# A change to a kernel

A Trainium2 kernel in raw Bass. Each change is traced through the code before it is run; then its result is given, and at the end why.

## The inputs

From the reference program:

~~~python
kernel_name = 'mk_seq_preln_d4_jaxref_r8_49b393'
~~~

The reference program's inputs, by name, type and shape:

~~~text
L0_attn_x: float32 [2, 512, 256]
L0_attn_Wq: float32 [256, 2048]
L0_attn_bq: float32 [2048]
L0_attn_Wk: float32 [256, 2048]
L0_attn_bk: float32 [2048]
L0_attn_Wv: float32 [256, 2048]
L0_attn_bv: float32 [2048]
L0_attn_Wo: float32 [2048, 256]
L0_attn_bo: float32 [256]
L0_ffn_router: float32 [256, 8]
L0_ffn_w_up_gate: float32 [8, 256, 352]
L0_ffn_w_down: float32 [8, 176, 256]
L0_ffn_shared_w_up_gate: float32 [256, 1408]
L0_ffn_shared_w_down: float32 [704, 256]
L1_attn_ln1_w: float32 [256]
L1_attn_ln1_b: float32 [256]
L1_attn_ln2_w: float32 [256]
L1_attn_ln2_b: float32 [256]
L1_attn_time_decay: float32 [256]
L1_attn_time_first: float32 [256]
L1_attn_tmk: float32 [256]
L1_attn_tmv: float32 [256]
L1_attn_tmr: float32 [256]
L1_attn_Wk: float32 [256, 256]
L1_attn_Wv: float32 [256, 256]
L1_attn_Wr: float32 [256, 256]
L1_attn_Wo: float32 [256, 256]
L1_attn_cmk: float32 [256]
L1_attn_cmr: float32 [256]
L1_attn_Wck: float32 [1024, 256]
L1_attn_Wcv: float32 [256, 1024]
L1_attn_Wcr: float32 [256, 256]
L1_ffn_wg: float32 [256, 8]
L1_ffn_fc1_w: float32 [8, 256, 1024]
L1_ffn_fc1_b: float32 [8, 1024]
L1_ffn_fc2_w: float32 [8, 1024, 256]
L1_ffn_fc2_b: float32 [8, 256]
L2_attn_norm_w: float32 [256]
L2_attn_in_proj_w: float32 [1024, 256]
L2_attn_conv_w: float32 [512, 1, 4]
L2_attn_conv_b: float32 [512]
L2_attn_x_proj_w: float32 [33, 512]
L2_attn_dt_w: float32 [512, 1]
L2_attn_dt_b: float32 [512]
L2_attn_A_log: float32 [512, 16]
L2_attn_D_param: float32 [512]
L2_attn_out_proj_w: float32 [256, 512]
L2_ffn_w_gate_up: float32 [2048, 256]
L2_ffn_w_proj: float32 [256, 1024]
L3_attn_wq: float32 [256, 256]
L3_attn_wk: float32 [256, 64]
L3_attn_wv: float32 [256, 64]
L3_attn_wo: float32 [256, 256]
L3_ffn_Wr: float32 [16, 256]
L3_ffn_bias: float32 [16]
L3_ffn_Wg: float32 [16, 256, 128]
L3_ffn_Wu: float32 [16, 256, 128]
L3_ffn_Wd: float32 [16, 128, 256]
L3_ffn_sWg: float32 [256, 128]
L3_ffn_sWu: float32 [256, 128]
L3_ffn_sWd: float32 [128, 256]
~~~

## The kernel

This version passes the check below. Parts that the changes do not touch are left out, as marked.

~~~python
from contextlib import ExitStack
import concourse.bass as bass
from concourse import mybir
import numpy as np
F32 = mybir.dt.float32
F32R = mybir.dt.float32r
BF16 = mybir.dt.bfloat16
U32 = mybir.dt.uint32
ALU = mybir.AluOpType
ACT = mybir.ActivationFunctionType
AX = mybir.AxisListType
P = 128
BATCH, SEQ, DM = 2, 512, 256
TOK = BATCH * SEQ
TT = TOK // P
KT = DM // P
ST = SEQ // P
# ... lines 18 to 35 left out
def build(nc, t, out):
    ctx = ExitStack()
    with ctx:
# ... lines 39 to 42 left out
        psum = ctx.enter_context(nc.psum_tensor("psum", [P, 8, 512], F32))
        bank = [psum[:, i, :] for i in range(8)]
# ... lines 45 to 62 left out
        ident_bf = sb("ident_bf", [P, P], BF16)
# ... lines 64 to 72 left out
        before = sb("before", [P, P], BF16)
        ones_bf = sb("ones_bf", [P, P], BF16)
# ... lines 75 to 86 left out
        s_x = sem("x_loaded")
# ... lines 88 to 90 left out
        s_var = sem("ln_variance_ready")
        s_rstd = sem("ln_rstd_ready")
        s_norm = sem("ln_tile_normalised")
# ... lines 94 to 131 left out
        s_res = sem("residual_added")
        ADDED = {"a0": 4, "m1": 8, "f1": 12, "m2": 16, "f2": 20, "a3": 24, "f3": 28}
# ... lines 134 to 153 left out
        def routing(g, w, wo_, ranks):
# ... lines 155 to 160 left out
            g.first = w.take(f"{name}_first", [P, TT, routed])
# ... lines 162 to 166 left out
            g.s_router, g.s_logits, g.s_diff, g.s_exp, g.s_chosen, g.s_count, g.s_weight = routing_sems
            g.turn = routings.next() + 1
        def gated(name, routed, shared, hidden, wo_, before_=None):
# ... lines 170 to 174 left out
            def parted(what, shape):
                at = wo_.at
                return (wo_.take(f"{name}_{what}", shape), w.take(f"{name}_{what}_high", shape, F32R),
                        nc.alloc_sbuf_tensor_at(f"{name}_{what}_low", shape, F32R, offset=at))
# ... lines 179 to 185 left out
            g.s_w, g.s_gu, g.s_silu, g.s_h, g.s_turn, g.s_hT, g.s_acc, g.s_res = gated_sems
# ... lines 187 to 199 left out
        for name, n in (("L1_attn_ln1_w", 2), ("L1_attn_ln1_b", 2), ("L1_attn_ln2_w", 2), ("L1_attn_ln2_b", 2),
# ... lines 201 to 203 left out
            ROWS_B[name] = sum(n_ for _, n_ in ROWS_B.values()), n
# ... lines 205 to 245 left out
        LOADED = {"m1": 16 * 7, "m2": 16 * 12, "a3": 16 * 16, "f3_router": 16 * 18}
# ... lines 247 to 250 left out
        s_mix = sem("m1_mix_ready")
        s_kvr_mm = sem("m1_kvr_product")
        s_kvr = sem("m1_kvr_ready")
        s_arg = sem("m1_exponent_ready")
        s_ex = sem("m1_exp_ready")
        s_y1 = sem("m1_recurrence_ready")
        s_o1_mm = sem("m1_out_product")
        s_x1 = sem("m1_mixed_ready")
# ... lines 259 to 268 left out
        ex = Gated()
        ex.name, ex.routed, ex.experts = "f1", EXPERTS1, EXPERTS1
        w, wo_ = work.fresh(), w_odd.fresh()
        routing(ex, w, wo_, 2)
# ... lines 273 to 292 left out
        ROWS_OF = ((0, 1), (1, 2), (2, 4), (4, 8))
# ... lines 294 to 459 left out
        s_high3 = sem("a3_high_part_ready")
        s_low3 = sem("a3_low_part_ready")
# ... lines 462 to 475 left out
        for c, (tile_, b) in enumerate(((0, 0), (None, 0), (0, 1), (None, 1), (1, 0), (1, 1))):
            toks = slice(b * SEQ, (b + 1) * SEQ)
            if tile_ is None:
# ... lines 479 to 538 left out
        def _(sp):
            sp.dma_start(x[:], t["L0_attn_x"].rearrange("b (j p) d -> p (b j) d", p=P)).then_inc(s_x, 16)
# ... lines 541 to 585 left out
            sp.wait_ge(ffn0.s_res, 4)
            sp.dma_start(ex.router[:], t["L1_ffn_wg"].rearrange("(k p) e -> p k e", p=P)).then_inc(ex.s_router, 16)
# ... lines 588 to 591 left out
            def load_rows(c):
                first, end = ROWS_OF[c]
                sp.dma_start(rows_in[:, first:end], slot_rows[first * CAP1:end * CAP1, :].rearrange("(e h p) d -> p e h d", p=P, h=CT)
# ... lines 595 to 605 left out
            sp.wait_ge(s_res, ADDED["m1"])
            sp.wait_ge(s_zeros, 1)
            sp.dma_start(slot_rows.rearrange("(p s) d -> p s d", p=P), taken[:, 0, 0:1, :].broadcast_to([P, 2 * TT, DM])
                         ).then_inc(s_cleared, 16)
            load_ternary(0)
            sp.dma_start(fc2_b[:], t["L1_ffn_fc2_b"].rearrange("(a e) d -> a e d", a=1).broadcast_to([P, EXPERTS1, DM])).then_inc(s_rows_b, 16)
# ... lines 612 to 640 left out
            for N in range(2 * STATE):
# ... lines 642 to 644 left out
                sp.dma_start(c_wide[N % 2][:], c_rows[n:n + 1, :].broadcast_to([P, TOK])).then_inc(s_cw[N % 2], 16)
# ... lines 646 to 690 left out
            for s, (e, b, m) in enumerate(g.steps):
                if m is not None:
                    if m >= WB:
                        sp.wait_ge(s_wh_mul, g.step0 + s - WB + 1)
                    sp.dma_start(g.share[m % WB][:], share_rows[e:e + 1, b * SEQ:(b + 1) * SEQ].broadcast_to([P, SEQ])
                                 ).then_inc(s_wb[m % WB], 16)
            for c in range(4):
                sp.wait_ge(s_res, ADDED["f3"] - 3 + c)
# ... lines 699 to 701 left out
        def _(pool):
# ... lines 703 to 714 left out
            ch.step(pool.tensor_copy(ident_bf[:], ident[:]))
            ch.step(pool.memset(ones_bf[:], 1.0))
# ... lines 717 to 720 left out
            ch.step(pool.affine_select(before[:], ones_bf[:], pattern=[[1, P]], base=0, channel_multiplier=-1,
# ... lines 722 to 726 left out
            def ln_rstd(n):
                pool.wait_ge(s_var, n + 1)
                pool.tensor_tensor(rstd[:], var_eps[:], half_neg[:], ALU.pow).then_inc(s_rstd, 1)
            def put_tokens():
                pool.wait_ge(s_cleared, 16)
                pool.wait_ge(s_norm, TT * 6)
                pool.wait_ge(ex.s_weight, ex.turn)
# ... lines 734 to 762 left out
            def spread_and_states():
                pool.wait_ge(s_norm, TT * 8)
# ... lines 765 to 785 left out
            def clear_stacks():
                pool.wait_ge(s_o5_mm, 4)
                pool.wait_ge(s_norm, TT * 9)
# ... lines 789 to 803 left out
            def clear_v():
                pool.wait_ge(s_res, ADDED["f2"])
                ch.step(pool.memset(v_all3[:], 0.0))
                ch.sync()
                pool.memset(v_all3[:, :, :, DH3:DH3 + 1], 1.0).then_inc(s_clear3, 1)
            def low_parts(g):
                for n, (value, high, low) in enumerate(to_split(g)):
                    pool.wait_ge(s_g_high, g.pieces0 + n + 1)
                    pool.tensor_tensor(low, value, high.bitcast(F32), ALU.subtract).then_inc(s_g_low, 1)
            pool.wait_ge(s_const, 1)
            ln_rstd(0)
            for n in range(1, LNS):
                ln_rstd(n)
                if n == 1:
                    low_parts(ffn0)
                if n == 5:
                    put_tokens()
                    take_outputs()
                if n == 7:
                    spread_and_states()
                if n == 8:
                    clear_stacks()
                    sum_squares()
                if n == 9:
                    clear_v()
                if n == 4:
                    pool.wait_ge(s_x1, 4)
                    pool.wait_ge(s_mix, 10)
                    for j in range(TT - 1):
                        ch.step(pool.tensor_tensor(x[:, j], x[:, j], xn[:, j], ALU.add))
                    ch.sync()
                    pool.tensor_tensor(x[:, TT - 1], x[:, TT - 1], xn[:, TT - 1], ALU.add).then_inc(s_sum, 1)
        @block.tensor
        def _(pe):
            def ln_turn(n, src, m=None):
                for b in range(BATCH):
                    for k in range(KT):
                        for j in range(ST):
                            if k == 0:
                                pe.wait_ge(s_norm, TT * n + b * ST + j + 1)
# ... lines 844 to 852 stand in the diff
                    pe.wait_ge(s_wkv0[u], 32 * i + 32)
                for k in range(KT):
                    mm = pe.matmul(bank[1][:], wkv0[u][:, 0, k, :], xnT[:, k, b * SEQ:(b + 1) * SEQ],
                                   start=(k == 0), stop=(k == KT - 1))
                mm.then_inc(s_k_mm, 1)
                pe.wait_ge(s_v, n)
                for j in range(ST):
                    for k in range(KT):
                        s0 = b * SEQ + j * P
                        mm = pe.matmul(bank[2][:, j * P:(j + 1) * P], xnT[:, k, s0:s0 + P], wkv0[u][:, 1, k, :],
                                       start=(k == 0), stop=(k == KT - 1))
                mm.then_inc(s_v_mm, 1)
            def scores(n):
                pe.wait_ge(s_q, n + 1)
                pe.wait_ge(s_k, n + 1)
                for j in (3, 2, 0, 1):
                    if j == 1 and not early(n, 1):
                        pe.wait_ge(s_pT1, n)
                    o = bank[3 + T_AT[j] // 512][:, T_AT[j] % 512:T_AT[j] % 512 + (j + 1) * P]
                    pe.matmul(o, qT[:, j * P:(j + 1) * P], kT[:, 0:(j + 1) * P], start=True, stop=False)
                    mm = pe.matmul(o[:, j * P:(j + 1) * P], ident_bf[:], mask_bf[:], start=False, stop=True)
                    if j != 2:
                        mm.then_inc(s_sc, 1)
            def turned_at(at):
                return (bank[0], bank[7], bank[5][:, 256:])[at // 512][:, at % 512:at % 512 + P]
            def turn_prob(n):
                pe.wait_ge(s_prob, n + 1)
                for i in (0, 1, 3, 2):
                    for j in range(i, ST):
                        at = S_AT[i] + (j - i) * P
                        mm = pe.transpose(turned_at(at),
                                          prob[:, T_AT[j] + i * P:T_AT[j] + (i + 1) * P], ident[:])
                    if i != 1:
                        mm.then_inc(s_pT_mm, 1)
            def attend(n, b):
                pe.wait_ge(s_v, n + 1)
# ... lines 889 to 940 left out
            def open_sums(c):
                pe.matmul(bank[c], ones_bf[0:1, :], zero_row[:], start=True, stop=True)
            def route(g, n, bias=None):
                pe.wait_ge(s_xT0, 2 * n + 2)
                pe.wait_ge(s_xT1, 2 * n + 2)
                pe.wait_ge(g.s_router, 16 * g.turn)
                for j in range(TT):
                    if bias is not None:
                        pe.matmul(bank[7][:, j * g.routed:(j + 1) * g.routed], ones_row[:], bias[:], start=True, stop=False)
                    for k in range(KT):
                        mm = pe.matmul(bank[7][:, j * g.routed:(j + 1) * g.routed], xnT[:, k, j * P:(j + 1) * P],
                                       g.router[:, k, :], start=(k == 0 and bias is None), stop=(k == KT - 1))
                mm.then_inc(g.s_logits, 1)
            def count_before(g):
                n = g.ranks * TT * g.routed
                pe.wait_ge(g.s_chosen, g.turn)
                pe.matmul(bank[7][:, 0:n], before[:], g.chosen[:, 0].rearrange("p j e -> p (j e)"), start=True, stop=False)
                pe.matmul(bank[7][:, 0:n], ones_bf[:], g.chosen[:, 1].rearrange("p j e -> p (j e)"),
                          start=False, stop=True).then_inc(g.s_count, 1)
            def wide_up(g, s):
                e, b, _ = g.steps[s]
# ... lines 962 to 969 left out
            def wide_down(g, s):
                e, b, _ = g.steps[s]
# ... lines 972 to 976 left out
            def gated_layer(g):
                steps = (g.pairs + g.single) * ST
                pe.wait_ge(g.s_weight, g.turn)
# ... lines 980 to 999 left out
                def turn(half, q, j, s):
# ... lines 1001 to 1014 left out
                def stage(what, half, q, j, back):
                    a = at(half, q, j, back)
                    if a is not None:
                        what(*a, g.steps0 + a[0] * steps + a[1] * ST + a[2])
                def step(half, q, j):
                    stage(gate_up, half, q, j, 0)
                    stage(turn, half, q, j, 1)
                    stage(down, half, q, j, 2)
                for half in range(2):
                    if half:
                        pe.wait_ge(g.s_res, 2 * g.half0 + 2)
# ... lines 1026 to 1034 left out
                        for j in range(ST):
                            step(half, g.pairs, j)
                    last, end = g.pairs + g.single - 1, g.steps0 + (half + 1) * steps
                    turn(half, last, ST - 1, end - 1)
                    down(half, last, ST - 2, end - 2)
                    down(half, last, ST - 1, end - 1)
            wt = Count()
            def turn_weights(jobs):
                for dst, blocks in jobs:
                    n = wt.next()
                    if n >= 4:
                        pe.wait_ge(s_wt, n - 3)
                    for c, src in enumerate(blocks):
                        o = bank[(0, 1, 4, 5)[n % 4]][:, c * P:(c + 1) * P]
                        if src.dtype == BF16:
                            mm = pe.matmul(o, src, ident_bf[:], start=True, stop=True)
                        else:
                            mm = pe.transpose(o, src, ident[:])
                    mm.then_inc(s_wt_mm, 1)
            def feature_major(wT, src, banks, m_n, done):
                for m in range(m_n):
                    for b in range(BATCH):
                        for k in range(KT):
                            mm = pe.matmul(bank[banks + m * BATCH + b], wT[:, k, m * P:(m + 1) * P],
                                           src[:, k, b * SEQ:(b + 1) * SEQ], start=(k == 0), stop=(k == KT - 1))
                        mm.then_inc(done, 1)
            def token_major(wT, src, banks, k_n, done):
                for j in range(TT):
                    for k in range(k_n):
                        mm = pe.matmul(bank[banks + j // 2][:, (j % 2) * DM:(j % 2 + 1) * DM], src[:, k, j * P:(j + 1) * P],
                                       wT[:, k, :], start=(k == 0), stop=(k == k_n - 1))
                    if j % 2:
                        mm.then_inc(done, 1)
            def recurrence1():
                pe.wait_ge(s_rows_b, 16 * len(ROWS_B))
                pe.wait_ge(ffn0.s_res, 4)
                pe.transpose(bank[7][:, 0:40], rows_b[:], ident[0:40, 0:40]).then_inc(s_cols_mm, 1)
# ... lines 1072 to 1078 stand in the diff
                feature_major(wT1["Wv"], xv, 4, KT, s_kvr_mm)
# ... lines 1080 to 1088 stand in the diff
                for m in range(MT):
                    for b in range(BATCH):
                        n = m * BATCH + b
                        if n >= 4:
                            pe.wait_ge(s_relu, n - 3)
                        for k in range(KT):
                            mm = pe.matmul(bank[4 + n % 4], wT1["Wck"][:, k, m * P:(m + 1) * P],
                                           ck[:, k, b * SEQ:(b + 1) * SEQ], start=(k == 0), stop=(k == KT - 1))
                        mm.then_inc(s_hid_mm, 1)
                pe.wait_ge(s_hid, MT * BATCH)
                token_major(wT1["Wcv"], hh, 4, MT, s_kv_mm)
            def experts1():
                def turn_slots(e):
                    c = (0, 1, 2, 2, 3, 3, 3, 3)[e]
                    pe.wait_ge(s_rows_in[c % 2], 16 * (c // 2) + 16)
                    if e:
                        pe.wait_ge(s_slots, e)
                    for k in range(KT):
                        for h in range(CT):
                            mm = pe.transpose(bank[4][:, k * CAP1 + h * P:k * CAP1 + (h + 1) * P],
                                              rows_in[:, e, h, k * P:(k + 1) * P], ident[:])
                    mm.then_inc(s_slots_mm, 1)
                def hidden(e):
                    pe.wait_ge(s_fc1[e % 2], FC1_0 + 16 * (e // 2) + 16)
                    pe.wait_ge(s_slots, e + 1)
                    for c in range(4):
                        if 4 * e + c >= 2:
                            pe.wait_ge(s_gelu, 4 * e + c - 1)
                        for m in range(2):
                            for k in range(KT):
                                mm = pe.matmul(bank[5 + c % 2][:, m * CAP1:(m + 1) * CAP1],
                                               fc1[e % 2][:, k, (2 * c + m) * P:(2 * c + m + 1) * P],
                                               slots[e % 2][:, k, :], start=(k == 0), stop=(k == KT - 1))
                        mm.then_inc(s_fc1_mm, 1)
                def outputs(e):
                    pe.wait_ge(s_fc2[e % 2], FC2_0 + 16 * (e // 2) + 16)
                    pe.wait_ge(s_gelu, 4 * e + 4)
                    if e >= 2:
                        pe.wait_ge(s_eo, e - 1)
                    for h in range(CT):
                        for m in range(MT):
# ... lines 1130 to 1135 stand in the diff
                    if e + 1 < EXPERTS1:
                        turn_slots(e + 1)
                    if e:
                        outputs(e - 1)
                outputs(EXPERTS1 - 1)
            def state_space2():
                pe.wait_ge(s_res, ADDED["f1"])
                pe.wait_ge(s_w1, LOADED["m2"])
                turn_weights(turns2)
                for c in range(CT2):
# ... lines 1146 to 1151 stand in the diff
                pe.wait_ge(s_xpT, 1)
                def project(m, banks, done):
                    for b in range(BATCH):
                        for k in range(KT):
                            mm = pe.matmul(bank[banks + b], inT[:, k, m * P:(m + 1) * P], xnT[:, k, b * SEQ:(b + 1) * SEQ],
                                           start=(k == 0), stop=(k == KT - 1))
                    mm.then_inc(done, 1)
                for c in range(CT2):
                    if c >= 2:
                        pe.wait_ge(s_in, c - 1)
                    project(c, 4 + 2 * (c % 2), s_in_mm)
                for c in range(CT2):
                    pe.wait_ge(s_u, c + 1)
                    for b in range(BATCH):
                        src = u2[:, c, b * SEQ:(b + 1) * SEQ]
                        pe.matmul(bank[2 + b], dtT[:, c, :], src, start=(c == 0), stop=(c == CT2 - 1))
                        mm = pe.matmul(bank[b][0:96], bcT[:, c].rearrange("p r n -> p (r n)"), src,
                                       start=(c == 0), stop=(c == CT2 - 1))
                mm.then_inc(s_ssm_mm, 1)
                def spread(N, n, c):
                    if not early(N, 1):
                        pe.wait_ge(s_scan, 2 * N + c - 1)
                    for b in range(BATCH):
                        mm = pe.matmul(bank[4 + 2 * c + b], select[:, bass.ds(n, 1), :].rearrange("p a c -> p (a c)"),
                                       bc2[:, b * SEQ:(b + 1) * SEQ], start=True, stop=True)
                    mm.then_inc(s_B_mm, 1)
                def add_state(N, c):
                    pe.wait_ge(s_hc, 2 * N + c + 1)
                    for b in range(BATCH):
                        mm = pe.matmul(bank[2 * c + b], ident[:], hc2[c][:, b, :], start=False, stop=True,
                                       skip_group_check=True)
                    mm.then_inc(s_y_mm, 1)
                pe.wait_ge(s_const, 2)
                pe.wait_ge(s_bc, 2)
                for half in range(2):
                    if half:
                        pe.wait_ge(s_y5, 2)
                        pe.wait_ge(s_sz, 2)
                    for c in range(4):
                        open_sums(c)
                    for c in range(2):
                        spread(STATE * half, 0, c)
                    with pe.Fori(0, STATE - 1) as n:
                        for c in range(2):
                            spread(STATE * half + n + 1, n + 1, c)
                            add_state(STATE * half + n, c)
                    for c in range(2):
                        add_state(STATE * half + STATE - 1, c)
                    pe.wait_ge(s_scan, 2 * STATE * (half + 1))
                    for c in range(2):
                        project(CT2 + 2 * half + c, 4 + 2 * c, s_z_mm)
                pe.wait_ge(s_y5, 4)
                token_major(outT, u2, 0, CT2, s_o5_mm)
            def ternary2():
                pe.wait_ge(s_tern, 3)
                pe.wait_ge(s_y5, 4)
                pe.wait_ge(s_sz, 4)
# ... lines 1209 to 1214 stand in the diff
                    open_sums(c)
                def gate_up(n):
                    b, m = n // MT, n % MT
                    if n >= 2:
                        pe.wait_ge(s_h6, n - 1)
                    for half in range(2):
                        for k in range(KT):
                            for part in (x_hi, x_lo):
                                mm = pe.matmul(bank[4 + 2 * (n % 2) + half], guT[:, k, (half * MT + m) * P:(half * MT + m + 1) * P],
                                               part[:, k, b * SEQ:(b + 1) * SEQ], start=(k == 0 and part is x_hi),
                                               stop=(k == KT - 1 and part is x_lo))
                    mm.then_inc(s_gu6_mm, 1)
                def down(n):
                    b, m = n // MT, n % MT
                    for part, ready in ((h_hi, s_hhi), (h_lo, s_hlo)):
                        pe.wait_ge(ready, n + 1)
                        for j in range(ST):
                            mm = pe.matmul(bank[2 * b + j // 2][:, (j % 2) * DM:(j % 2 + 1) * DM], part[n % 2][:, j * P:(j + 1) * P],
                                           prT[:, m, :], start=False, stop=True, skip_group_check=True)
                    mm.then_inc(s_down6, 1)
                for n in range(BATCH * MT + 1):
                    if n < BATCH * MT:
                        gate_up(n)
                    if n:
                        down(n - 1)
                pe.wait_ge(s_ssq, BATCH * MT)
                for j in range(TT):
# ... lines 1242 to 1248 stand in the diff
                    if n < 4:
                        pe.wait_ge(s_xT0, 9 + b)
                        pe.wait_ge(s_xT1, 9 + b)
                    else:
                        pe.wait_ge(s_low3, n - 3)
                    for k in range(KT):
                        mm = pe.matmul(bank[bank_][0:rows], wT[k], xnT[:, k, b * SEQ:(b + 1) * SEQ], start=(k == 0), stop=(k == KT - 1))
                    mm.then_inc(s_qk3_mm, 1)
                wq = [[wq3[:, k, c * P:(c + 1) * P] for k in range(KT)] for c in range(KT)]
                wk = [wk3[:, k, :] for k in range(KT)]
                project(0, wq[0], P, 0, 4)
                project(1, wk, GROUPS3 * DH3, 0, 5)
                project(2, wq[0], P, 1, 6)
                project(3, wk, GROUPS3 * DH3, 1, 7)
                project(4, wq[1], P, 0, 4)
                project(5, wq[1], P, 1, 5)
                pe.wait_ge(s_low3, 3)
                for j in range(TT):
                    for k in range(KT):
                        mm = pe.matmul(bank[6][:, j * 64:(j + 1) * 64], xnT[:, k, j * P:(j + 1) * P], wv3[:, k, :],
                                       start=(k == 0), stop=(k == KT - 1))
                mm.then_inc(s_qk3_mm, 1)
                def scores(n, i):
                    t_, heads, diagonal = MAX_JOBS3[i]
                    at, u, wide, s0 = NJ3 * n + i, n % STACKS3, P if diagonal else t_ * P, t_ * P if diagonal else 0
                    if i == 0:
                        pe.wait_ge(s_stack3[u], STACK3 * (n // STACKS3 + 1))
                    if at >= 3:
                        pe.wait_ge(s_max3, at - 2)
                    o = bank[SCORES3[at % 3]][:, 0:len(heads) * wide].rearrange("p (h c) -> p h c", h=len(heads))
                    mm = pe.matmul(o, q_stack3[u][0:96, t_ * P:(t_ + 1) * P], k_stack3[u][0:96, heads[0]:heads[-1] + 1, s0:s0 + wide],
                                   start=True, stop=not diagonal)
                    if diagonal:
                        mm = pe.matmul(o, ident_bf[:], mask_bf[:].unsqueeze(1).broadcast_to([P, len(heads), P]),
                                       start=False, stop=True)
                    mm.then_inc(s_sc3, 1)
# ... lines 1285 to 1291 left out
                def turned_scores(n, i):
                    t_, heads = JOBS3[i]
                    at, u, wide, s0 = NJ3 * n + i, n % STACKS3, (t_ + 1) * P, (ST - 1 - t_) * P
                    if i == 0:
                        pe.wait_ge(s_mrow3, n + 1)
                        if n == 0:
                            pe.wait_ge(s_low3, 6)
                    if at >= 3:
                        pe.wait_ge(s_exp3, at - 2)
                    o = bank[TURNED3[at % 3]][:, 0:len(heads) * wide].rearrange("p (h c) -> p h c", h=len(heads))
                    for h, j in enumerate(heads):
                        pe.matmul(o[:, h], k_stack3[u][:, j, s0:s0 + P], q_stack3[u][:, s0:], start=(h == 0), stop=False,
                                  skip_group_check=True)
                    pe.matmul(o[:, :, 0:P], ident_bf[:], maskT_bf[:].unsqueeze(1).broadcast_to([P, len(heads), P]),
                              start=False, stop=True, skip_group_check=True).then_inc(s_scT3, 1)
                def attend(n, s):
                    g, b = n // BATCH, n % BATCH
                    if s == 0:
                        if n == 0:
                            pe.wait_ge(s_low3, 7)
                        else:
                            pe.wait_ge(s_pvT3, n)
                        pe.wait_ge(s_exp3, NJ3 * (n + 1))
                    for j in range(REP3):
                        job = next(i for i, (t_, heads) in enumerate(JOBS3) if t_ == ST - 1 - s and j in heads)
                        wide = (ST - s) * P
                        at = PROB3[job] + JOBS3[job][1].index(j) * wide
                        mm = pe.matmul(bank[6][32 * j:32 * j + 32, s * P:], v_all3[:, b * ST + s, g, :],
                                       probT3[n % 2][:, at:at + wide], start=(s == 0), stop=(s == ST - 1), tile_position=(0, 32 * j),
                                       skip_group_check=True)
                    if s == ST - 1:
                        mm.then_inc(s_pv3, 1)
                def turn_back(n):
                    pe.wait_ge(s_pvT3, n + 1)
                    if n + 2 < UNITS3:
                        pe.wait_ge(s_mrow3, n + 3)
                    if n >= 1:
                        pe.wait_ge(s_o3, n)
# ... lines 1330 to 1335 stand in the diff
                        turn_max(0)
                for n in range(UNITS3 + 2):
                    ahead, now, done, back = n + 1 < UNITS3, n < UNITS3, 1 <= n <= UNITS3, n >= 2
                    for i in range(NJ3):
                        at = NJ3 * (n + 1) + LEAD3 + i
                        if at < NJ3 * UNITS3:
                            scores(at // NJ3, at % NJ3)
                        if ahead and i == NJ3 - 2:
                            turn_max(n + 1)
                        if now:
                            turned_scores(n, i)
                        if i == 1 and back:
                            turn_back(n - 2)
                        if i in (3, 6) and done:
                            attend(n - 1, i // 3 - 1)
                    if done:
                        attend(n - 1, 2)
                        attend(n - 1, 3)
                pe.wait_ge(s_o3, UNITS3)
                for b in range(BATCH):
                    for k in range(KT):
                        for j in range(ST):
                            mm = pe.transpose(bank[2 * b + k][:, j * P:(j + 1) * P], o3[:, b * ST + j, k * P:(k + 1) * P], ident[:])
                        mm.then_inc(s_oT3_mm, 1)
                pe.wait_ge(s_oT3, 4)
                token_major(wo3, o3T, 4, KT, s_wo3_mm)
            def experts3():
                g = ffn3
                pe.wait_ge(s_res, ADDED["a3"])
                pe.wait_ge(s_w1, LOADED["f3_router"])
# ... lines 1366 to 1371 stand in the diff
                pe.wait_ge(g.s_router, 16 * g.turn)
                for b in range(BATCH):
                    for k in range(KT):
                        mm = pe.matmul(bank[6 + b][0:EXPERTS3], g.router[:, k, :], xnT[:, k, b * SEQ:(b + 1) * SEQ],
                                       start=(k == 0), stop=(k == KT - 1))
                mm.then_inc(g.s_logits, 1)
                pe.wait_ge(s_xhi, 9)
                pe.wait_ge(s_xlo, 9)
                wide_up(g, 0)
                pe.wait_ge(s_cols, 2 + BATCH)
                for j in range(TT):
                    mm = pe.transpose(bank[3][:, j * EXPERTS3:(j + 1) * EXPERTS3], logitsT[:, j * P:(j + 1) * P],
                                      ident[0:EXPERTS3, 0:EXPERTS3])
                mm.then_inc(g.s_count, 1)
                wide_up(g, 1)
                for c in range(2):
                    open_sums(c)
                wide_down(g, 0)
                wide_up(g, 2)
                pe.wait_ge(g.s_weight, g.turn)
                for j in range(TT):
                    mm = pe.transpose(bank[2 + j // ST][0:EXPERTS3, (j % ST) * P:(j % ST + 1) * P], g.tmp[2][:, j, :], ident[:])
                mm.then_inc(s_cols_mm, 1)
                pe.wait_ge(s_cols, 3 + BATCH)
                for c in range(2, 4):
                    open_sums(c)
                wide_down(g, 1)
                for s in range(3, len(g.steps)):
# ... lines 1400 to 1411 stand in the diff
            experts1()
            state_space2()
            ternary2()
            attention3()
            experts3()
        @block.scalar
        def _(act):
            def ln_copy(m):
                for b in range(BATCH):
                    act.wait_ge(s_turn, KT * BATCH * m + KT * b + 1)
                    act.copy(xnT[:, 0, b * SEQ:(b + 1) * SEQ], bank[2 * b][:]).then_inc(s_xT0, 1)
            ln_copy(0)
            with act.Fori(0, HEADS0 // 2) as i:
                for u in range(2):
                    for b in range(BATCH):
                        n = 4 * i + 2 * u + b
                        act.wait_ge(s_v_mm, n + 1)
                        act.copy(v0[:, b], bank[2][:].rearrange("p (j d) -> p j d", j=ST)).then_inc(s_v, 1)
                        for r, j in enumerate((3, 2, 0, 1)):
                            if j != 0:
                                act.wait_ge(s_nmax, 3 * n + min(r, 2) + 1)
                            act.activation(prob[:, T_AT[j]:T_AT[j] + (j + 1) * P],
                                           bank[3 + T_AT[j] // 512][:, T_AT[j] % 512:T_AT[j] % 512 + (j + 1) * P],
                                           ACT.Exp, bias=nmax[:, j:j + 1], accum_out=rsum[:, j:j + 1]).then_inc(s_exp, 1)
                        act.wait_ge(s_pT_mm, 3 * n + 1)
                        act.copy(probT[:, 0:512], bank[0][:]).then_inc(s_pT0, 1)
            def high_parts(g, m):
                act.wait_ge(g.s_w, 16 * g.loads)
                if g.half0:
                    act.wait_ge(s_oT3_mm, 4)
                else:
                    act.wait_ge(s_wo_mm, 4)
                for value, high, low in to_split(g):
                    act.copy(high, value).then_inc(s_g_high, 1)
                ln_copy(m)
                plain = 2 * (6 if g.half0 else 2)
# ... lines 1448 to 1450 left out
            def gated_layer(g):
# ... lines 1452 to 1460 left out
                def turned(s, odd, q=None):
                    n = P if q is not None and g.single else len(g.rows) * P
# ... lines 1463 to 1466 left out
            act.wait_ge(ffn0.s_diff, ffn0.turn)
# ... lines 1468 to 1481 left out
            def recurrence1():
# ... lines 1483 to 1486 left out
                for n, dst in enumerate((kk, vv, sr)):
                    for m in range(KT):
# ... lines 1489 to 1491 left out
                        if n < 2:
                            act.copy(o, src).then_inc(s_kvr, 1)
                        else:
                            act.activation(o, src, ACT.Sigmoid).then_inc(s_kvr, 1)
                for m in range(KT):
                    for c in range(4):
                        act.wait_ge(s_arg, 4 * m + c + 1)
                        act.activation(tm[c][:], tm[c][:], ACT.Exp).then_inc(s_ex, 1)
# ... lines 1500 to 1508 left out
            def experts1():
                ln_copy(4)
                act.wait_ge(ex.s_diff, ex.turn)
                act.activation(ex.small[1][:], ex.small[0][:], ACT.Exp).then_inc(ex.s_exp, 1)
# ... lines 1513 to 1621 left out
            def experts3():
                g = ffn3
                act.wait_ge(s_res, ADDED["a3"])
# ... lines 1625 to 1635 left out
                act.wait_ge(g.s_logits, g.turn)
                for b in range(BATCH):
                    act.activation(logitsT[:, b * SEQ:(b + 1) * SEQ], bank[6 + b][0:EXPERTS3], ACT.Identity, bias=bias_col[:]).then_inc(s_cols, 1)
                for s in range(len(g.steps)):
# ... lines 1640 to 1642 left out
                    if s == 0:
                        act.wait_ge(g.s_diff, g.turn)
# ... lines 1645 to 1647 left out
        def _(dve):
# ... lines 1649 to 1651 left out
            def layernorm(n, src, dst, done=None, first=1, per=1):
                for j in range(TT):
                    if done is not None and j % 2 == 0:
                        dve.wait_ge(done, first + per * (j // 2))
                    ln_stats(src, j)
                normalise(n, src, dst)
            def normalise(n, src, dst):
# ... lines 1659 to 1662 left out
                dve.tensor_scalar(var_eps[:], meanvar[:, :, 1], LN_EPS, None, ALU.add).then_inc(s_var, 1)
                dve.wait_ge(s_rstd, n + 1)
                for j in range(TT):
                    dve.tensor_scalar(dst[:, j, :], src[:, j, :], meanvar[:, j, 0:1], rstd[:, j:j + 1],
                                      ALU.subtract, ALU.mult).then_inc(s_norm, 1)
# ... lines 1668 to 1671 left out
            dve.wait_ge(s_x, 16)
# ... lines 1673 to 1725 left out
            def add_residual(n):
                for c in range(4):
                    o = x[:, 2 * c:2 * c + 2, :]
                    dve.wait_ge(s_wo_mm, c + 1)
                    dve.tensor_tensor(o, o, bank[c][:].rearrange("p (j d) -> p j d", j=2), ALU.add).then_inc(s_res, 1)
            add_residual(0)
            def pick_two(g):
# ... lines 1733 to 1740 left out
                no = expert_no[:, 0:g.routed].unsqueeze(1).broadcast_to([P, TT, g.routed])
                for c, o in enumerate((g.first, g.second)):
                    ch.step(dve.tensor_tensor(o[:], no, g.top_f[:, :, c:c + 1].broadcast_to([P, TT, g.routed]), ALU.is_equal))
                ch.sync()
            def wide(small, g):
                return small[:].unsqueeze(2).broadcast_to([P, TT, g.routed])
            def choose(g, positions=True):
                dve.wait_ge(g.s_logits, g.turn)
# ... lines 1749 to 1752 left out
                if positions:
                    if g.ranks == 1:
                        ch.step(dve.tensor_tensor(g.chosen[:, 0], g.first[:], g.second[:], ALU.add))
                    else:
                        ch.step(dve.tensor_copy(g.chosen[:, 0, 0:TT], g.first[:]))
# ... lines 1758 to 1761 left out
                    for e in range(g.routed):
                        ins = dve.tensor_tensor_scan(g.chosen[:, 1, 1:, e], ones_bf[:, 0:n - 1], g.chosen[:, 0, 0:n - 1, e], 0.0,
# ... lines 1764 to 1770 left out
            def shares(g):
                dve.wait_ge(g.s_exp, g.turn)
# ... lines 1773 to 1777 left out
                ch.step(dve.tensor_tensor(g.tmp[0][:], g.first[:], wide(g.small[3], g), ALU.mult))
# ... lines 1779 to 1782 left out
                if g is ffn3:
                    ins.then_inc(g.s_weight, 1)
# ... lines 1785 to 1789 left out
            def wide_mul(g, s):
# ... lines 1791 to 1795 left out
                if m is not None:
# ... lines 1797 to 1810 left out
            layernorm(1, x, xn, s_res)
# ... lines 1812 to 1815 left out
            dve.wait_ge(g.s_count, g.turn)
            dve.scalar_tensor_tensor(g.weight[:, :, 0:g.routed], bank[7][:, 0:TT * g.routed].rearrange("p (j e) -> p j e", j=TT),
                                     float(CAP0), g.tmp[2][:], ALU.is_lt, ALU.mult).then_inc(g.s_weight, 1)
            dve.wait_ge(g.s_weight, g.turn)
            def gated_layer(g):
# ... lines 1821 to 1833 left out
                def low(s, odd, q=None):
                    n = P if q is not None and g.single else len(g.rows) * P
# ... lines 1836 to 1838 left out
                def end(half):
                    low(g.steps0 + (half + 1) * steps - 1, 1, g.pairs)
                    dve.wait_ge(g.s_acc, g.half0 + half + 1)
                    for c in range(2):
                        o = x[:, half * ST + 2 * c:half * ST + 2 * c + 2, :]
                        dve.tensor_tensor(o, o, bank[6 + c].rearrange("p (j d) -> p j d", j=2), ALU.add).then_inc(g.s_res, 1)
# ... lines 1845 to 1851 left out
            def mix(names, outs, dif, n):
# ... lines 1853 to 1857 left out
                for name, o in zip(names, outs):
                    for k in range(KT):
                        dve.scalar_tensor_tensor(o[:, k].rearrange("p (b s) -> p b s", b=BATCH),
                                                 dif[:, k].rearrange("p (b s) -> p b s", b=BATCH), col_b(name, k),
                                                 xp[:, k, :, 0:SEQ], ALU.mult, ALU.add).then_inc(s_mix, 1)
            def recurrence1():
# ... lines 1864 to 1866 left out
                dve.wait_ge(ffn0.s_res, 4)
                layernorm(2, x, xn)
                layernorm(3, xn, xb, s_norm, TT * 2 + 2, 2)
# ... lines 1870 to 1874 left out
                for m in range(KT):
# ... lines 1876 to 1879 left out
                    dve.wait_ge(s_kvr, 6)
# ... lines 1881 to 1883 left out
                    for b in range(BATCH):
                        ch.step(dve.tensor_tensor_scan(pp[:, b, 1:], decay[:, m:m + 1].broadcast_to([P, SEQ]), K[:, b],
# ... lines 1886 to 1895 left out
                    dve.wait_ge(s_ex, 4 * m + 4)
# ... lines 1897 to 1913 left out
                for c in range(4):
                    o = xn[:, 2 * c:2 * c + 2, :]
                    dve.wait_ge(s_o1_mm, c + 1)
                    dve.tensor_tensor(o, o, bank[c].rearrange("p (j d) -> p j d", j=2), ALU.add).then_inc(s_x1, 1)
                layernorm(4, xn, xb, s_x1)
# ... lines 1919 to 1926 left out
                for c in range(4):
# ... lines 1928 to 1931 left out
                    dve.tensor_tensor(x[:, 2 * c:2 * c + 2, :], x[:, 2 * c:2 * c + 2, :], o, ALU.add).then_inc(s_res, 1)
            def experts1():
                g = ex
                dve.memset(taken[:, 0, 0, :], 0.0).then_inc(s_zeros, 1)
                layernorm(5, x, xn, s_res, ADDED["a0"] + 1)
                ln_copy(4)
                choose(g)
                dve.wait_ge(g.s_count, g.turn)
                counts = bank[7][:, 0:2 * TT * g.routed].rearrange("p (r j e) -> p r j e", r=2, j=TT)
                for r, one_hot in enumerate((g.first, g.second)):
# ... lines 1942 to 1954 left out
                dve.tensor_scalar(slot_at[:], give_f[:].rearrange("p r j -> p (r j)"), float(NOWHERE), None, ALU.add).then_inc(g.s_weight, 1)
                dve.wait_ge(s_cleared, 16)
                dve.memset(taken[:], 0.0).then_inc(s_zeros, 1)
                def quantise(c):
                    groups = lambda a: a.rearrange("p (g c) -> p g c", c=GROUP)
                    wide_ = lambda a: a[:].unsqueeze(2).broadcast_to([P, CHUNK6 // GROUP, GROUP])
# ... lines 1961 to 1991 left out
                for e in range(EXPERTS1):
# ... lines 1993 to 1998 left out
                    dve.tensor_tensor(eo[u][:], psum[:, 2 * u:2 * u + 2, 0:DM], fc2_b[:, e:e + 1, :].broadcast_to([P, CT, DM]), ALU.add
                                      ).then_inc(s_eo, 1)
                for c in range(4):
# ... lines 2002 to 2008 left out
                    ins.then_inc(s_res, 1)
                    dve.wait_ge(s_res, ADDED["m1"] + c + 1)
# ... lines 2011 to 2014 left out
            def state_space2():
                normalise(6, x, xn)
                for j in range(TT):
                    dve.wait_ge(s_norm, TT * 6 + j + 1)
# ... lines 2019 to 2025 left out
                dve.scalar_tensor_tensor(var_eps[:], meanvar[:, :, 1], LN_EPS, meanvar[:, :, 0], ALU.add, ALU.add).then_inc(s_var, 1)
                dve.wait_ge(s_rstd, 8)
                for j in range(TT):
                    dve.tensor_scalar(xb2[:, j, :], xn[:, j, :], rstd[:, j:j + 1], None, ALU.mult).then_inc(s_norm, 1)
# ... lines 2030 to 2040 left out
                dve.tensor_copy(dtT[:], turned[:, :, 2 * STATE:2 * STATE + 1].broadcast_to([P, CT2, P])).then_inc(s_xpT, 1)
# ... lines 2042 to 2114 left out
                for c in range(4):
                    o = x[:, 2 * c:2 * c + 2, :]
                    dve.wait_ge(s_o5_mm, c + 1)
                    dve.tensor_tensor(o, o, bank[c].rearrange("p (j d) -> p j d", j=2), ALU.add).then_inc(s_res, 1)
            state_space2()
            def ternary2():
                layernorm(8, x, xn, s_res, ADDED["f1"] + 1)
# ... lines 2122 to 2140 left out
                for j in range(TT):
                    ins = dve.scalar_tensor_tensor(x[:, j, :], bank[j // 2][:, (j % 2) * DM:(j % 2 + 1) * DM], inv6[:, j:j + 1],
                                                   x[:, j, :], ALU.mult, ALU.add)
                    if j % 2:
                        ins.then_inc(s_res, 1)
            ternary2()
            def attention3():
                layernorm(9, x, xn, s_res, ADDED["m2"] + 1)
# ... lines 2149 to 2182 left out
                def outputs(n):
# ... lines 2184 to 2188 left out
                    dve.tensor_tensor(o3[:, b * ST:(b + 1) * ST, g * 32:(g + 1) * 32].rearrange("p t (j c) -> p t j c", j=REP3),
                                      o[:, :, :, 0:DH3], rinv3[:].unsqueeze(3).broadcast_to([P, ST, REP3, DH3]),
# ... lines 2191 to 2201 left out
                for c in range(4):
                    o = x[:, 2 * c:2 * c + 2, :]
                    dve.wait_ge(s_wo3_mm, c + 1)
                    dve.tensor_tensor(o, o, bank[4 + c].rearrange("p (j d) -> p j d", j=2), ALU.add).then_inc(s_res, 1)
            def experts3():
# ... lines 2207 to 2209 left out
                layernorm(10, x, xn, s_res, ADDED["f2"] + 1)
# ... lines 2211 to 2221 left out
                dve.wait_ge(g.s_count, g.turn)
# ... lines 2223 to 2235 left out
                for c in range(4):
                    dve.wait_ge(s_wdown, g.step0 + len(g.steps) - (1 if c < 2 else 0))
                    o = x[:, 2 * c:2 * c + 2, :]
                    dve.tensor_tensor(o, o, bank[c].rearrange("p (j d) -> p j d", j=2), ALU.add).then_inc(s_res, 1)
# ... lines 2240 to 2276 left out
~~~

## The check

Each version is built for the chip and then run in the instruction-level simulator with its race detector on. The run must end, and the outputs must be finite and agree with the reference within bounds. A version can fail by a data race, a semaphore race, a deadlock, NaN or inf, wrong values, a read of memory that it has not written, or a refusal by the build. The simulator fills memory that was never written with NaN and refuses most reads of bytes that still belong to an earlier tile. The race detector takes semaphore waits and drains, with what follows from them, as order. Queue order serves between TensorE's matmuls and transposes, except in the row-tile case below; on another engine it does not order a compute instruction's write after an earlier compute instruction's read, whatever the distance. It also counts as data races, when nothing orders them, two engines on one PSUM bank and 32-partition quadrant, reads included; two matmuls from different row tiles of one tiling mode into one bank and quadrant; and two Pool instructions in which different Q7 cores both read or both write the same 16 partitions, the cores being counted from each operand's start partition. A wait on an engine's compute instruction covers its earlier compute instructions. Most reads of SBUF or PSUM bytes last written under another tensor's name are refused, padding included.

## Change 1, to the kernel above

~~~diff
--- before.py
+++ after.py
@@ -844,9 +844,23 @@
                             mm = pe.transpose(bank[2 * b + k][:, j * P:(j + 1) * P],
                                               src[:, b * ST + j, k * P:(k + 1) * P], ident[:])
                         mm.then_inc(s_turn, 1)
+            def keep_busy(c, n):
+                for _ in range(n):
+                    pe.matmul(bank[c].rearrange("p (a c) -> p a c", a=ST), ident_bf[:], ones_bf[:].unsqueeze(1).broadcast_to([P, ST, P]),
+                              start=True, stop=True)
+            def busy_until_normalised(n, c, done=None, first=0, per=1):
+                for j in range(4):
+                    if done is not None:
+                        pe.wait_ge(done, first + per * (j + 1))
+                    keep_busy(c, 4)
+                pe.wait_ge(s_var, n + 1)
+                keep_busy(c, 3)
+                pe.wait_ge(s_rstd, n + 1)
             pe.wait_ge(s_const, 1)
             pe.wait_ge(s_rows, 16 * 5)
             pe.transpose(bank[7][:, 0:112], rows_a[:], ident[0:112, 0:112]).then_inc(s_cols_mm, 1)
+            pe.wait_ge(s_x, 16)
+            busy_until_normalised(0, 4)
             ln_turn(0, xn)
             def kv(n, i, u, b):
                 if b == 0:
@@ -1072,7 +1086,11 @@
                 pe.wait_ge(s_w1, LOADED["m1"])
                 turn_weights(turns1)
                 pe.wait_ge(s_wt, len(turns1))
+                busy_until_normalised(3, 6, s_norm, 2 * TT, 2)
                 ln_turn(3, xb, 2)
+                keep_busy(6, 8)
+                pe.wait_ge(s_mix, 1)
+                keep_busy(6, 2)
                 pe.wait_ge(s_mix, 2)
                 feature_major(wT1["Wk"], xk, 0, KT, s_kvr_mm)
                 pe.wait_ge(s_mix, 4)
@@ -1080,9 +1098,18 @@
                 pe.wait_ge(s_mix, 6)
                 pe.wait_ge(s_kvr, 2)
                 feature_major(wT1["Wr"], xr, 0, KT, s_kvr_mm)
+                pe.wait_ge(s_ex, 8)
+                pe.wait_ge(s_kvr, 6)
+                keep_busy(6, 80)
                 pe.wait_ge(s_y1, 2)
                 token_major(wT1["Wo"], kk, 0, KT, s_o1_mm)
+                busy_until_normalised(4, 6, s_x1)
                 ln_turn(4, xb, 3)
+                keep_busy(6, 10)
+                pe.wait_ge(s_mix, 7)
+                keep_busy(6, 4)
+                pe.wait_ge(s_mix, 8)
+                keep_busy(6, 4)
                 pe.wait_ge(s_mix, 10)
                 token_major(wT1["Wcr"], cr, 0, KT, s_cr_mm)
                 pe.wait_ge(s_mix, 8)
@@ -1130,6 +1157,8 @@
                             mm = pe.matmul(bank[2 * (e % 2) + h][:, 0:DM], hid1[e % 2][:, m, h * P:(h + 1) * P], fc2[e % 2][:, m, :],
                                            start=(m == 0), stop=(m == MT - 1))
                     mm.then_inc(s_eo_mm, 1)
+                pe.wait_ge(ex.s_weight, ex.turn)
+                keep_busy(6, 100)
                 turn_slots(0)
                 for e in range(EXPERTS1):
                     hidden(e)
@@ -1146,6 +1175,7 @@
                     mm = pe.transpose(bank[7][:, c * 64:c * 64 + 33], xp_raw[:, c * P:(c + 1) * P], ident[0:33, 0:33])
                 mm.then_inc(s_cols_mm, 1)
                 pe.wait_ge(s_wt, len(turns1) + len(turns2))
+                busy_until_normalised(7, 6, s_norm, 6 * TT, 2)
                 ln_turn(7, xb2)
                 pe.wait_ge(s_xT0, 8)
                 pe.wait_ge(s_xT1, 8)
@@ -1209,6 +1239,7 @@
                 pe.wait_ge(s_res, ADDED["m2"])
                 turn_weights(turns6)
                 pe.wait_ge(s_wt, len(turns1) + len(turns2) + len(turns6))
+                busy_until_normalised(8, 6)
                 ln_turn(8, xn)
                 pe.wait_ge(s_xlo, 5)
                 for c in range(4):
@@ -1242,7 +1273,7 @@
                     mm = pe.matmul(bank[4][:, j:j + 1], sumsq[:, j * P:(j + 1) * P], ones_col[:], start=True, stop=True)
                 mm.then_inc(s_ssq_mm, 1)
             def attention3():
-                pe.wait_ge(s_res, ADDED["f2"])
+                busy_until_normalised(9, 6, s_res, ADDED["f2"] - 4)
                 ln_turn(9, xn)
                 pe.wait_ge(s_w1, LOADED["a3"])
                 def project(n, wT, rows, b, bank_):
@@ -1330,6 +1361,7 @@
                     for j in range(ST):
                         mm = pe.transpose(bank[7][:, j * P:(j + 1) * P], pvT3[:, j * P:(j + 1) * P], ident[:])
                     mm.then_inc(s_back3, 1)
+                keep_busy(3, 24)
                 for at in range(NJ3 + LEAD3):
                     scores(at // NJ3, at % NJ3)
                     if at == NJ3 + LEAD3 - 2:
@@ -1366,6 +1398,7 @@
                 for k in range(KT):
                     mm = pe.transpose(bank[7][:, k * 16:(k + 1) * 16], wr_raw[:, k * P:(k + 1) * P], ident[0:16, 0:16])
                 mm.then_inc(s_cols_mm, 1)
+                busy_until_normalised(10, 0, s_res, ADDED["a3"] - 4)
                 ln_turn(10, xn)
                 pe.wait_ge(s_xT0, 12)
                 pe.wait_ge(s_xT1, 12)
@@ -1400,12 +1433,14 @@
                     wide_up(g, s)
                     wide_down(g, s - 1)
                 wide_down(g, len(g.steps) - 1)
+            busy_until_normalised(1, 4, s_res)
             ln_turn(1, xn)
             pe.wait_ge(ffn0.s_w, 16 * 12)
             route(ffn0, 1)
             count_before(ffn0)
             gated_layer(ffn0)
             recurrence1()
+            busy_until_normalised(5, 0, s_res, ADDED["m1"] - 4)
             ln_turn(5, xn)
             route(ex, 2)
             count_before(ex)
~~~

### Trace

1. Hunks in order.
 - Helpers: `keep_busy(c, n)` writes all of `bank[c]` from `ident_bf` and `ones_bf`. `busy_until_normalised` adds waits on `done`, `s_var`, `s_rstd`. Then `s_x` wait and bank 4 before `ln_turn(0)`.
 - recurrence1: bank 6 before `ln_turn(3)`, around `s_mix` 1, after `s_ex` 8 and `s_kvr` 6, before `ln_turn(4)`, around `s_mix` 7 and 8.
 - experts1: `ex.s_weight` wait, then bank 6, 100 times.
 - state_space2 and ternary2: bank 6 before `ln_turn(7)` and `ln_turn(8)`.
 - attention3: the wait for `ADDED["f2"]` is replaced by stepped waits with bank 6; later bank 3, 24 times.
 - experts3: bank 0. Main line: bank 4 before `ln_turn(1)`, bank 0 before `ln_turn(5)`.

2. Is the new matmul legal? The output `bank[c].rearrange("p (a c) -> p a c", a=ST)` is [128, 4, 128], 512 fp32, one 2 KiB bank. The stationary operand is [128, 128] bf16. The moving operand is [128, 4, 128] with a zero step, the form the kernel already gives with `mask_bf[:].unsqueeze(1).broadcast_to(...)`. `start=True, stop=True` closes every group. All 128 rows are used, so there is one row tile. Legal.

3. Are the operands written? Pool does `ch.step(pool.tensor_copy(ident_bf[:], ident[:]))`, then `ch.step(pool.memset(ones_bf[:], 1.0))`. PE has waited `s_const` 1 first. The line that raises `s_const` is left out. `scores` reads `ident_bf` and `mask_bf`, with `s_const` 1 the only constants wait printed for it, and Pool waits for the same value only after building all of these. Nothing printed puts the increment ahead of `ones_bf`, the next instruction after `ident_bf`. This stays a small unseen point.

4. Opening, bank 4. The only earlier PE write is to bank 7 (`rows_a`). PE waits `s_x` 16, runs 16 matmuls, waits `s_var` 1, runs 3, waits `s_rstd` 1. DVE's LN 0 needs `s_x`; Pool's `ln_rstd(0)` needs `s_const` and `s_var`. The `rows_a` transpose, which raises `s_cols_mm` to 1, is issued before these waits, so a DVE wait for 1 cannot close a cycle.

5. LN 1, bank 4. The first wait is `s_res` >= 0 + 1*1 = 1, ahead of any matmul. Bank 4 held attention scores, read by DVE for the maximum and by ACT in `ACT.Exp`. Could a reader remain? `s_res` 1 comes from `add_residual`, which waits `s_wo_mm` 1. The output product follows every `s_prob` wait of `turn_prob`, and the probabilities follow those reads. Ordered. The waits are 1, 2, 3, 4, and `add_residual(0)` has four increments.

6. LN 3, bank 6. `recurrence1` starts with `pe.wait_ge(ffn0.s_res, 4)`. The DVE adds that read `bank[6 + c]` increment it twice per half, 4 in total, so the bank is free. `turn_weights` uses 0, 1, 4, 5. The waits are `s_norm` 18, 20, 22, 24; LN 2 raises it from 16 to 24 by itself. Then `s_var` 4 and `s_rstd` 4: DVE's LN 3 and Pool's `ln_rstd(3)` need nothing later from PE.

7. The 8 and 2 matmuls around `s_mix` 1 precede `feature_major(wT1["Wv"], xv, 4, ...)`, the next user of bank 6. On PE, matmuls start and complete in program order, as the Trainium skill's TensorE page states, so write after write holds.

8. `keep_busy(6, 80)`. Banks 4 to 7 hold the `Wv` product, which ACT copies to `vv`. Each of three products gives 2 increments of `s_kvr`; `vv` is complete at 4 and everything at 6. The new `pe.wait_ge(s_kvr, 6)` therefore covers the read of bank 6. Could `s_ex` 8 hang? ACT gives 4 per `m`, two `m`, 8 in total. `s_arg` comes from DVE, which waits `s_kvr` 6 and `s_ex` 4*m+4; all PE products for these are already issued. No cycle.

9. LN 4, bank 6. `s_x1` waits are 1 to 4, raised after `s_o1_mm` 1 to 4, issued just before. `token_major(wT1["Wo"], kk, 0, ...)` and `ln_turn` use banks 0 to 3, so nobody reads 6. `s_mix` goes 6 to 10 with two names times KT = 2; 7 and 8 precede the existing wait for 10. Later the hidden product takes 4 + n%4 on the same queue.

10. LN 5, bank 0. Waits are `s_res` 5, 6, 7, 8. Bank 0 held the `Wcr` product for c = 0. The reader lines are left out, but the DVE add for c = 0, which gives `s_res` 5, consumes the gate made from bank 0. Banks 1 to 3 are not touched before `ln_turn(5)`, which waits for `s_norm` 41. Bank 0 is the one freed first.

11. experts1, bank 6, 100 times. Its last contents are `token_major(wT1["Wcv"], hh, 4, ...)`, bank 6 at c = 2, read before `s_res` 7; PE has already waited for 8. `ex.s_weight` at `ex.turn` comes from DVE's `slot_at` instruction, after `g.s_count`, which `count_before(ex)` has issued. DVE's wait for `s_cleared` comes after it. No deadlock. `route` and the counts are in bank 7.

12. LN 7, bank 6. `hidden` used banks 5 and 6, read for gelu; `outputs(7)` waits `s_gelu` 32, the total. The waits are `s_norm` 50, 52, 54, 56, and LN 6 reaches 56. `s_var` 8 is the `var_eps` step in state_space2, and Pool runs `ln_rstd(7)` before `spread_and_states`. Reachable.

13. LN 8, bank 6. The z products filled 4 to 7; `pe.wait_ge(s_sz, 4)` and `s_res` `ADDED["m2"]` stand before. For `s_rstd` 9 Pool must leave `spread_and_states`, whose PE counterparts are all issued.

14. LN 9. The removed wait was `s_res` 20. The new ones are 16 + 1 to 16 + 4 = 17, 18, 19, 20, so the last restores it. Bank 6 was gate or up output of odd n; n = 7 is the last. `down(7)` waited `s_hhi` 8 and `s_hlo` 8, made from those reads. The adds giving 17 to 20 read banks 0 to 3 only. Does dropping 20 before the first matmul expose bank 6? No, by those two waits.

15. `keep_busy(3, 24)`. Bank 3 was `ln_turn(9)`'s b = 1, k = 1, copied to `xnT`. `project(2, ...)` has b = 1 and waits `s_xT0` 10 and `s_xT1` 10, so the copy is complete. Projections use 4 to 7; attention scores come later on PE.

16. LN 10, bank 0. `experts3` has already waited `s_res` 24; the new waits 21 to 24 are met. Bank 0 held turned `o3`, covered by `pe.wait_ge(s_oT3, 4)`. `s_rstd` 11 follows `clear_v`, which needs only `f2`.

17. Semaphore side: PE adds only waits, no increments. `s_var`, `s_norm`, `s_x1` and `s_res` rise on DVE alone, `s_rstd` on Pool alone, and all targets lie on the counts above. No value written by `keep_busy` is read: each bank is next opened by a fresh start or a transpose.

18. Weighing. No fault was found. The riskiest access is `keep_busy(6, 80)` over a bank ACT reads, closed by `pe.wait_ge(s_kvr, 6)`; next is bank 0 before LN 5, closed by `s_res` 5. Residual doubt lies in the unprinted `s_const` increment and the unprinted readers of the `Wcr` product. The version is expected to pass.

Verdict before the run: it passes the check (chance of passing: 88 in 100).

### Result

The version passed the check. It also gave the right result on a Trainium2 chip.

## Why change 1 passed

A near version failed with a data race:

~~~text
PsumBankConflict: PSUM bank conflict (core 0): PE WRITE(psum) and the earlier DVE READ(psum) both use PSUM bank 7, partitions 0-31, and nothing orders them: the earlier instruction is DVE instruction #1463 and engine PE is only synchronized with DVE instructions through #1462.
[cut]
~~~

From that version to this one:

~~~diff
--- before.py
+++ after.py
@@ -1362,5 +1362,5 @@
                         mm = pe.transpose(bank[7][:, j * P:(j + 1) * P], pvT3[:, j * P:(j + 1) * P], ident[:])
                     mm.then_inc(s_back3, 1)
-                keep_busy(7, 24)
+                keep_busy(3, 24)
                 for at in range(NJ3 + LEAD3):
                     scores(at // NJ3, at % NJ3)
~~~

The riskiest place is the filler before the first scores of `attention3`. `keep_busy(3, 24)` overwrites bank 3, last filled by `ln_turn(9, xn)` for b = 1, k = 1. Its copy is covered: `project(2, wq[0], P, 1, 6)` has n < 4 and b = 1, so PE has already passed `pe.wait_ge(s_xT1, 9 + b)`, that is 10. The earlier residual reads are covered by `s_res` 20. Later PE writes follow in program order.

The near version wrote bank 7 there. `project(3, wk, GROUPS3 * DH3, 1, 7)` had filled it, and the highest `s_low3` value PE had awaited was 3: project 4 waits for 1, project 5 for 2, then `pe.wait_ge(s_low3, 3)`. Those values release banks 4, 5 and 6, where the next products go. No wait for 4 stands before the filler. The message fits: PE is synchronized with DVE through #1462 and the read of bank 7 is #1463, likely the fourth projection's reader, whose lines are left out. The message gives the deciding rule: PE and DVE accesses to one bank and quadrant must be ordered. The Trainium skill's PSUM page says such an overlap raises an error on the chip and can spoil the data. The near version on a chip: not run.

The trace in hindsight. Step 15 decided it: bank 3's copy is awaited through `s_xT1` 10. It did not note that bank 7's reader was still unawaited at that spot, so step 18 ranked `keep_busy(6, 80)` as riskiest instead.

Step 14 is false in "n = 7 is the last", so "`down(7)` waited `s_hhi` 8 and `s_hlo` 8" does not name the last waits either. The definition of `MT` is left out, but `hidden` makes 4 x 2 = 8 blocks, which `outputs` sums over `range(MT)`. So `BATCH * MT` is 16, the last n is 15, and the waits are for 16. n = 15 is odd too, so bank 6 stays covered.

Step 3 rested on the unprinted `s_const` increment and step 10 on unprinted readers of the `Wcr` product; the pass settles both for the simulator.

To carry over. When filler matmuls are added to a PSUM bank, name the last reader of that bank and count the semaphore value PE has already awaited at that exact point; a wait that released neighbouring banks may stop one short of this one.
